# A change to a kernel

A Trainium2 kernel in raw Bass. Each change is traced through the code before it is run; then its result is given, and at the end why.

## The inputs

From the reference program:

~~~python
kernel_name = 'mk_cond_resid_d4_seqx_r2_b9a6c9'
~~~

The reference program's inputs, by name, type and shape:

~~~text
x: float32 [128, 128, 2048]
cond_128: float32 [128, 128]
fside_S_0: float32 [128]
L0_cond_weight: float32 [128, 32, 9]
L0_cond_c_weight: float32 [128, 128]
L1_cond_W0: float32 [128, 128]
L1_cond_b0: float32 [128]
L1_cond_W1: float32 [128, 128]
L1_cond_b1: float32 [128]
L1_cond_W2: float32 [128, 8]
L1_cond_b2: float32 [8]
L1_cond_weight: float32 [8, 128, 128, 1]
L1_cond_bias_k: float32 [8, 128]
L2_cond_W0: float32 [128, 128]
L2_cond_b0: float32 [128]
L2_cond_W1: float32 [128, 128]
L2_cond_b1: float32 [128]
L2_cond_W2: float32 [128, 8]
L2_cond_b2: float32 [8]
L2_cond_weight: float32 [8, 128, 128, 1]
L2_cond_bias_k: float32 [8, 128]
L3_cond_weight: float32 [128, 32, 9]
L3_cond_c_weight: float32 [128, 128]
~~~

## The kernel

This version passes the check below. Parts that the changes do not touch are left out, as marked.

~~~python
import concourse.bass as bass
from concourse import mybir
from contextlib import ExitStack
def cond_resid_kernel(nc: bass.Bass, a, out):
    f32, f32r = mybir.dt.float32, mybir.dt.float32r
    ALU, ACT, AX = mybir.AluOpType, mybir.ActivationFunctionType, mybir.AxisListType
    B, C, L = a["x"].shape
    GROUP = a["W0"].shape[0]
    TAPS = a["W0"].shape[1] // C
    G = C // GROUP
    PH = C // GROUP
    N = L // PH
    BLK = (PH + TAPS - 1) // PH
    HALO = BLK // 2
    K = a["e0"].shape[0]
    KI = K + 1
    DMA = 16
    ODD = 2
# ... lines 19 to 25 left out
    with ctx:
        def sb(name, shape, dt=f32):
            return ctx.enter_context(nc.sbuf_tensor(name, shape, dt))
        def sem(name):
            return ctx.enter_context(nc.semaphore(name))
        x_in = sb("x_in", [C, ODD, L])
        x_ch = sb("x_ch", [C, PH, N])
        x_ph = sb("x_ph", [C, G, N])
        x_hi = sb("x_hi", [C, G, N + 2 * HALO], f32r)
        x_lo = sb("x_lo", [C, G, N + 2 * HALO], f32r)
        x1_ph = sb("x1_ph", [C, G, N])
        x1_ch = sb("x1_ch", [C, PH, N])
        x1_hi = sb("x1_hi", [C, PH, N], f32r)
        x1_lo = sb("x1_lo", [C, PH, N], f32r)
        x3_ch = sb("x3_ch", [C, PH, N])
        x3_ph = sb("x3_ph", [C, G, N])
        x3_hi = sb("x3_hi", [C, G, N + 2 * HALO], f32r)
        x3_lo = sb("x3_lo", [C, G, N + 2 * HALO], f32r)
        x4_ph = sb("x4_ph", [C, G, N])
        x4_ch = sb("x4_ch", [C, PH, N])
        x_out = sb("x_out", [C, ODD, L])
        band = [x_out[:, l, 0:BLK * PH * C].rearrange("r (j g o) -> r j g o", j=BLK * PH, g=G)
                for l in range(2)]
        w_hi = [sb(f"w_hi{l}", [C, BLK, G, C], f32r) for l in range(2)]
        w_lo = [sb(f"w_lo{l}", [C, BLK, G, C], f32r) for l in range(2)]
        expert = [sb(f"expert{l}", [C, KI, C]) for l in range(2)]
        mix = [sb(f"mix{l}", [C, B, KI]) for l in range(2)]
        weighted = sb("weighted", [C, KI, C])
        mixed = [sb(f"mixed{l}", [C, C]) for l in range(2)]
# ... lines 55 to 67 stand in the diff
        ones = sb("ones", [C, C])
        turn = sb("turn", [C, C])
        in_rank = sb("in_rank", [C, GROUP])
        spread_cq = sb("spread_cq", [C, GROUP, PH])
        in_group = sb("in_group", [C, G])
        b2 = sb("b2", [1, 2, K])
        bias_k = sb("bias_k", [K, 2, C])
        top = [sb(f"top{l}", [B, 1]) for l in range(2)]
        total = [sb(f"total{l}", [B, 1]) for l in range(2)]
# ... lines 77 to 85 stand in the diff
        small = spare[:, 0:a["small"].shape[1]]
        columns = iter(range(small.shape[1]))
        def take(width):
            first = [next(columns) for _ in range(width)][0]
            return small[:, first:first + width]
        cond_t, side = take(B), take(1)
# ... lines 92 to 98 stand in the diff
                pair[1][:, 0, :], pair[1][:, 1, :]]
        conv_bank = bank[0:2]
        mid_bank = quad
        m_ps = bank[6][:, 0:C]
# ... lines 103 to 110 stand in the diff
        h1_done = sem("hidden1_in_psum")
        h1_ready = sem("hidden1_in_sbuf")
        h2_done = sem("hidden2_in_psum")
        h2_ready = sem("hidden2_in_sbuf")
        score_done = sem("scores_in_psum")
        top_ready = sem("score_maximum_negated")
# ... lines 117 to 133 stand in the diff
        vec_weighted = sem("expert_vectors_weighted")
        vec_summed = sem("expert_vectors_summed")
        turn_ready = sem("channel_order_matrix_ready")
        bias3_done = sem("x3_bias_by_channel_in_psum")
        bias3_all = sem("x3_bias_by_channel_in_sbuf")
# ... lines 139 to 152 stand in the diff
        mix_ready = sem("mixed_matrices_ready")
        m_done = sem("middle_matrix_in_psum")
        m_ready = sem("middle_matrix_in_sbuf")
# ... lines 156 to 166 left out
        x4_ready = sem("x4_group_evacuated")
        x4_moved = sem("x4_moved_to_channel_rows")
# ... lines 169 to 179 stand in the diff
            def load(b, slot):
                sp.dma_start(x_in[:, slot, :], x_rows[b, :, :, :]).then_inc(x_loaded[slot], DMA)
            def move_x(b):
                for g in range(G):
                    sp.dma_start(x_ph[:, g, :], x_ch[of_group(g), :, :]
                                 ).then_inc(x_moved, DMA)
            def move_x1(b, g):
                sp.wait_ge(x1_ready, G * b + g + 1)
                sp.dma_start(x1_ch[of_group(g), :, :], x1_ph[:, g, :]
                             ).then_inc(x1_moved, DMA)
            def move_x4(b, g):
                if g == 0:
                    wait(sp, x_joined, 2 * b)
                sp.wait_ge(x4_ready, G * b + g + 1)
                sp.dma_start(x4_ch[of_group(g), :, :], x4_ph[:, g, :]
                             ).then_inc(x4_moved, DMA)
            def store(b, slot):
                sp.dma_start(out_rows[b, :, :, :], x_out[:, slot, :]).then_inc(x_stored[slot], DMA)
            def move_x3(b):
                sp.wait_ge(x3_ready, 2 * b + 2)
                for g in range(G):
                    sp.dma_start(x3_ph[:, g, :], x3_ch[of_group(g), :, :]
                                 ).then_inc(x3_moved[g], DMA)
            def step(b, slot, whole=True):
                if whole or b >= 1:
                    move_x3(b - 1)
                move_x1(b, 0)
                if whole or b + 1 < B:
                    move_x(b + 1)
                for g in range(1, G):
                    move_x1(b, g)
                if whole or b + 3 < B:
                    load(b + 3, (slot + 3) % ODD)
                for g in range(G):
                    if g == G - 1 and (whole or b >= 2):
                        store(b - 2, slot)
                    if whole or b >= 1:
                        move_x4(b - 1, g)
            def place_taps(l):
                sp.wait_ge(band_zeroed, l + 1)
                taps = a[f"W{l}"].rearrange("c (k g o) -> c k g o", k=TAPS, g=G)
                for p in range(PH):
# ... lines 222 to 237 stand in the diff
            for b in range(B - 4, B):
                step(b, b % ODD, whole=False)
# ... lines 240 to 244 left out
            sp.wait_ge(x_joined, 2 * B)
            store(B - 1, 1)
            for slot in range(ODD):
                sp.wait_ge(x_stored[slot], DMA * B // ODD)
        @block.gpsimd
        def _(pool):
            pool.memset(band[0][:, :, :, :], 0.0).then_inc(band_zeroed, 1)
            pool.memset(ident[:, :], 0.0).then_inc(zeroed, 1)
            pool.memset(ones[:, :], 1.0).then_inc(zeroed, 1)
            for h in (x_hi, x_lo, x3_hi, x3_lo):
                for edge in (h[:, :, 0:HALO], h[:, :, N + HALO:N + 2 * HALO]):
                    pool.memset(edge.bitcast(f32), 0.0).then_inc(zeroed, 1)
            pool.wait_ge(zeroed, ALL_ZEROED)
            pool.affine_select(out=ident[:, :], in_=ident[:, :], compare_op=ALU.not_equal, fill=1.0,
# ... lines 259 to 264 stand in the diff
                if half == 0:
                    act.wait_ge(x_loaded[slot], DMA * (turn + 1))
                    wait(act, x_moved, DMA * G * b)
                phases = slice(half * PH // 2, (half + 1) * PH // 2)
                nc.scalar.copy(x_ch[:, phases, :],
                               x_in[:, slot, :].rearrange("c (n p) -> c p n", p=PH)[:, phases, :]
                               ).then_inc(x_cut, 1)
            def round_x(b):
                act.wait_ge(x_moved, DMA * G * (b + 1))
                wait(act, conv1_done, G * b)
                nc.scalar.copy(x_hi[:, :, HALO:N + HALO], x_ph[:, :, :]).then_inc(x_hi_ready, 1)
# ... lines 276 to 291 stand in the diff
                                     ).then_inc(h2_ready, 1)
            for l in range(2):
# ... lines 294 to 312 stand in the diff
                    wait(act, x_stored[slot], DMA * turn)
                phases = slice(half * PH // 2, (half + 1) * PH // 2)
                nc.scalar.copy(x_out[:, slot, :].rearrange("c (n p) -> c p n", p=PH)[:, phases, :],
# ... lines 316 to 324 stand in the diff
                    wait(act, x4_moved, DMA * G * b)
                act.wait_ge(conv4_done, G * b + g + 1)
                nc.scalar.activation(x4_ph[:, g, :], conv_bank[g % 2], ACT.Identity,
                                     bias=bias4_now[:, g:g + 1]).then_inc(x4_ready, 1)
            def evacuate_x3(b):
                act.wait_ge(bias3_ready, b + 1)
                for half in range(2):
                    act.wait_ge(mid_done, PH * b + PH // 2 * (half + 1))
                    phases = slice(half * PH // 2, (half + 1) * PH // 2)
                    nc.scalar.activation(x3_ch[:, phases, :], mid_bank[:, phases, :], ACT.Identity,
                                         bias=bias3_now[:, :]).then_inc(x3_ready, 1)
            def step(b, slot, turn, first=False, last=False):
                evacuate_x1(b, 0)
                if not first:
                    join(b - 2, slot, turn - 1, 0)
                evacuate_x1(b, 1)
                if not first:
                    join(b - 2, slot, turn - 1, 1)
                evacuate_x1(b, 2)
                evacuate_x1(b, 3)
                for g in range(G):
                    if not (isinstance(b, int) and b == 0):
                        evacuate_x4(b - 1, g)
                    if g == 0 and not (last and slot == 1):
                        round_x(b + 1)
# ... lines 350 to 361 stand in the diff
            for b in range(B - ODD, B):
                step(b, b % ODD, b // ODD, last=True)
            for half in range(2):
                join(B - 2, 0, B // ODD - 1, half)
            for g in range(G):
                evacuate_x4(B - 1, g)
            for half in range(2):
                join(B - 1, 1, B // ODD - 1, half)
        @block.vector
        def _(dve):
            dve.wait_ge(ident_ready, 1)
            nc.vector.tensor_reduce(in_rank[:, :], ident[:, :].rearrange("p (g c) -> p c g", g=G),
                                    AX.X, ALU.add).then_inc(masks_ready, 1)
            nc.vector.tensor_reduce(in_group[:, :], ident[:, :].rearrange("p (g c) -> p g c", g=G),
                                    AX.X, ALU.add).then_inc(masks_ready, 1)
            dve.wait_ge(masks_ready, 2)
            nc.vector.tensor_copy(spread_cq[:, :, :],
                                  in_rank[:, :].unsqueeze(2).broadcast_to([C, GROUP, PH])
                                  ).then_inc(masks_ready, 1)
            nc.vector.tensor_copy(turn[:, :].rearrange("p (c g) -> p c g", g=G), by_channel(ident[:, :])
                                  ).then_inc(turn_ready, 1)
            for l in range(2):
# ... lines 384 to 462 stand in the diff
                                        mix[l][:, b, :].unsqueeze(2).broadcast_to([C, KI, C]),
                                        ALU.mult).then_inc(weighted_ready, 1)
            def sum_experts(b, l):
                dve.wait_ge(weighted_ready, 2 * b + l + 1)
                if l == 0:
                    to = mixed[0][:, :].rearrange("p (c g) -> p g c", g=G)
                    terms = weighted[:, :, :].rearrange("p k (g c) -> p g c k", g=G)
                else:
                    to, terms = mixed[1][:, :], weighted[:, :, :].rearrange("p k c -> p c k")
                nc.vector.tensor_reduce(to, terms, AX.X, ALU.add).then_inc(mix_ready, 1)
# ... lines 473 to 479 left out
            def low_m(b):
                dve.wait_ge(m_split, 2 * b + 1)
                nc.vector.tensor_tensor(m_lo[:, :], m_t[:, :], m_hi[:, :].bitcast(f32), ALU.subtract
                                        ).then_inc(m_split, 1)
            def set_bias3(b):
                if isinstance(b, int) and b == 0:
                    dve.wait_ge(bias3_all, 1)
                wait(dve, x3_ready, 2 * b)
                nc.vector.tensor_scalar(bias3_now[:, :], bias3_ch[:, bass.ds(b, 1)], 0.0, None, ALU.add
                                        ).then_inc(bias3_ready, 1)
            def split_x1(b):
                dve.wait_ge(x1_moved, DMA * G * (b + 1))
                for q in range(PH + 1):
                    if q < PH:
                        nc.vector.tensor_copy(x1_hi[:, q, :], x1_ch[:, q, :]).then_inc(x1_high, 1)
# ... lines 495 to 499 left out
            def split_x3(b):
                for g in range(G + 1):
                    if g < G:
                        dve.wait_ge(x3_moved[g], DMA * (b + 1))
                        nc.vector.tensor_copy(x3_hi[:, g, HALO:N + HALO], x3_ph[:, g, :]
                                              ).then_inc(x3_high, 1)
                    if g >= 1:
                        dve.wait_ge(x3_high, G * b + g)
                        nc.vector.tensor_tensor(x3_lo[:, g - 1, HALO:N + HALO], x3_ph[:, g - 1, :],
                                                x3_hi[:, g - 1, HALO:N + HALO].bitcast(f32),
                                                ALU.subtract).then_inc(x3_split, 1)
            def set_bias4(b):
                wait(dve, x4_ready, G * b)
                nc.vector.tensor_scalar(bias4_now[:, :], bias4[:, :, b], 0.0, None, ALU.add
                                        ).then_inc(bias4_ready, 1)
            def step(b, last=False):
                copy_m(b)
                if not last:
                    weight_experts(b + 1, 0)
                high_m(b)
                if not last:
                    sum_experts(b + 1, 0)
                low_m(b)
                split_x3(b - 1)
                if not last:
                    weight_experts(b + 1, 1)
                set_bias3(b)
                if not last:
# ... lines 528 to 561 stand in the diff
            step(B - 1, last=True)
            split_x3(B - 1)
        @block.tensor
        def _(pe):
            pe.wait_ge(small_loaded, DMA)
            for l in range(2):
                nc.tensor.matmul(bank[l][:, 0:B], w0[l][:, :], cond_t[:, :], start=True, stop=True
                                 ).then_inc(h1_done, 1)
            for l in range(2):
                nc.tensor.matmul(bank[6 + l][:, 0:B], cw[l][:, :], cond_t[:, :], start=True, stop=True
                                 ).then_inc(ctx_done, 1)
            for l in range(2):
# ... lines 574 to 579 stand in the diff
                pe.wait_ge(h2_ready, l + 1)
# ... lines 581 to 615 stand in the diff
                    for w, x in ((w_hi, hi), (w_hi, lo), (w_lo, hi)):
                        mm = nc.tensor.matmul(conv_bank[g % 2], w[l][:, m, g, :], x[:, g, m:m + N],
                                              start=(m == 0 and x is hi and w is w_hi),
# ... lines 619 to 626 stand in the diff
                        pe.wait_ge(x1_ready, g + 3)
                    elif not isinstance(b, int) or b >= 2:
                        pe.wait_ge(x4_ready, G * (b - 2) + g + 3)
                    conv(0, g, x_hi, x_lo, conv1_done)
            def conv4(b, after_x4=False):
                for g in range(G):
# ... lines 633 to 637 left out
                    else:
                        pe.wait_ge(x1_ready, G * (b + 1) + g + 3)
                    conv(1, g, x3_hi, x3_lo, conv4_done)
            def middle_matrix(b):
                pe.wait_ge(mix_ready, 2 * b + 2)
                wait(pe, m_ready, b)
                nc.tensor.matmul(m_ps, mixed[0][:, :], mixed[1][:, :], start=True, stop=True
                                 ).then_inc(m_done, 1)
            def middle(b):
                wait(pe, x3_ready, 2 * b)
# ... lines 648 to 654 left out
            def step(b):
                middle_matrix(b)
# ... lines 657 to 683 stand in the diff
                step(b)
            conv4(B - 1, after_x4=True)
def kernel(**inputs):
# ... lines 687 to 693 left out
    laid = {
# ... lines 695 to 697 left out
        "e0_t": v["L1_cond_weight"][..., 0].transpose(0, 2, 1),
# ... lines 699 to 718 left out
~~~

## The check

Each version is built for the chip and then run in the instruction-level simulator with its race detector on. The run must end, and the outputs must be finite and agree with the reference within bounds. A version can fail by a data race, a semaphore race, a deadlock, NaN or inf, wrong values, a read of memory that it has not written, or a refusal by the build. The simulator fills memory that was never written with NaN and refuses most reads of bytes that still belong to an earlier tile.

## Change 1, to the kernel above

~~~diff
--- before.py
+++ after.py
@@ -55,13 +55,15 @@
         m_t = sb("m_t", [C, C])
         m_hi = sb("m_hi", [C, C], f32r)
         m_lo = sb("m_lo", [C, C], f32r)
-        bias1 = sb("bias1", [C, B])
+        att_saved = [nc.dram_tensor(f"att_saved{l}", [B, KI], f32).ap() for l in range(2)]
+        bias1_ch = sb("bias1_ch", [C, B])
+        bias1 = sb("bias1", [C, G, B])
+        bias1_now = sb("bias1_now", [C, G])
         bias_l = [sb(f"bias_l{l}", [C, B]) for l in range(2)]
         bias4_ch = sb("bias4_ch", [C, B])
         bias4 = sb("bias4", [C, G, B])
         bias3 = sb("bias3", [C, B])
         bias3_ch = sb("bias3_ch", [C, B])
-        carried = sb("carried", [C, B])
         bias3_now = sb("bias3_now", [C, 1])
         bias4_now = sb("bias4_now", [C, G])
         ident = sb("ident", [C, C])
@@ -77,9 +79,6 @@
         share = [sb(f"share{l}", [B, 1]) for l in range(2)]
         att = [sb(f"att{l}", [B, KI]) for l in range(2)]
         att_t = [sb(f"att_t{l}", [K, B]) for l in range(2)]
-        att_diag = [t[0:B, :, :].rearrange("p g n -> p (g n)")[:, 0:B * KI] for t in (x1_ch, x4_ch)]
-        expert_t = x3_ph[:, :, :].rearrange("p g n -> p (g n)")[:, 0:K * C].rearrange(
-            "p (k c) -> p k c", k=K)
         vec_part = x3_ch[:, :, :].rearrange("p q n -> p (q n)")[:, 0:B * K].rearrange(
             "p (b k) -> p b k", k=K)
         spare = x3_ph[:, G // 2:, :].rearrange("p g n -> p (g n)")
@@ -92,7 +91,7 @@
         w0, w1, cw, w2, b0, b1 = ([take(width) for l in range(2)] for width in (C, C, C, K, 1, 1))
         spare = x3_ch[:, PH // 2:, :].rearrange("p q n -> p (q n)")
         h1, h2 = ([spare[:, (2 * n + l) * B:(2 * n + l + 1) * B] for l in range(2)] for n in range(2))
-        bias4_g = x4_ph[:, 0, 0:G * B].rearrange("p (g b) -> p g b", g=G)
+        bias1_g, bias4_g = (x4_ph[:, n, 0:G * B].rearrange("p (g b) -> p g b", g=G) for n in range(2))
         pair = [ctx.enter_context(nc.psum_tensor(f"pair{n}", [C, 2, N], f32)) for n in range(2)]
         quad = ctx.enter_context(nc.psum_tensor("quad", [C, PH, N], f32))
         bank = [pair[0][:, 0, :], pair[0][:, 1, :], *(quad[:, n, :] for n in range(PH)),
@@ -103,8 +102,7 @@
         vec_ps = pair[1][:, :, 0:K // 2 * B]
         small_loaded = sem("small_operands_loaded")
         rows_loaded = sem("b2_and_bias_k_loaded")
-        experts_loaded = sem("experts_loaded")
-        expert_t_loaded = sem("transposed_experts_loaded")
+        experts_loaded = [sem(f"experts{l}_loaded") for l in range(2)]
         taps_placed = [sem(f"conv_taps_placed{l}") for l in range(2)]
         zeroed = sem("ident_ones_halos_filled")
         ident_ready = sem("identity_ready")
@@ -117,17 +115,18 @@
         exp_ready = sem("exponentials_ready")
         share_ready = sem("one_over_their_sum")
         att_ready = sem("attention_ready")
-        diag_ready = sem("attention_on_diagonal")
+        att_stored = [sem(f"attention{l}_in_dram") for l in range(2)]
+        mix_loaded = [sem(f"attention{l}_on_all_partitions") for l in range(2)]
         att_t_done = sem("attention_transposed_in_psum")
         att_t_ready = sem("attention_transposed_in_sbuf")
-        mix_done = sem("mix_third_in_psum")
-        mix_copied = sem("mix_third_in_sbuf")
         bias_l_done = sem("layer_bias_in_psum")
         bias_l_ready = sem("layer_bias_in_sbuf")
         ctx_done = sem("context_in_psum")
         ctx_ready = sem("context_bias_in_sbuf")
         masks_ready = sem("spread_and_group_masks")
-        bias4_g_ready = sem("bias4_masked_by_group")
+        masked_ready = sem("bias1_and_bias4_masked_by_group")
+        bias1_done = sem("bias1_in_psum")
+        bias1_all = sem("bias1_in_sbuf")
         bias4_done = sem("bias4_in_psum")
         bias4_all = sem("bias4_in_sbuf")
         vec_done = sem("expert_vectors_in_psum")
@@ -139,14 +138,23 @@
         eye_ready = sem("identity_expert_written")
         band_zeroed = sem("band_zeroed")
         band_ready = sem("band_with_residual")
-        w_hi_ready = sem("conv_weights_high")
-        w_lo_ready = sem("conv_weights_low")
+        w_hi_ready = sem("conv1_weights_high")
+        w_lo_ready = sem("conv1_weights_low_first_columns")
+        w_lo_rest = sem("conv1_weights_low_other_columns")
+        band4_ready = sem("conv4_band_with_residual")
+        w4_hi_ready = sem("conv4_weights_high")
+        w4_lo_ready = sem("conv4_weights_low")
         weighted_ready = sem("experts_weighted")
         x_loaded = [sem(f"x_loaded{n}") for n in range(ODD)]
         x_cut = sem("x_half_cut_in_phases")
+        x_cut_rest = sem("second_half_of_first_x_cut")
         x_moved = sem("x_moved_to_phase_rows")
         x_hi_ready = sem("x_high_ready")
         x_lo_ready = sem("x_low_ready")
+        x_hi_first = sem("x_high_group_of_first_batch_ready")
+        x_lo_first = sem("x_low_group_of_first_batch_ready")
+        x_lo_second = sem("x_low_group_of_second_batch_ready")
+        bias1_ready = sem("bias1_ready")
         conv1_done = sem("conv1_group_done")
         x1_ready = sem("x1_group_evacuated")
         x1_moved = sem("x1_moved_to_channel_rows")
@@ -169,11 +177,17 @@
         x_joined = sem("x_out_half_joined")
         x_stored = [sem(f"x_stored{n}") for n in range(ODD)]
         ALL_ZEROED = 2 + 4 * 2
-        THIRDS = 3
-        THIRD = B * KI // THIRDS
         def wait(eng, s, value):
             if not (isinstance(value, int) and value <= 0):
                 eng.wait_ge(s, value)
+        def residual_of(l, q):
+            same = ident[:, :].rearrange("r (o q) -> r q o", q=PH)[:, q, :]
+            return (band[l][:, PH * HALO + PH - 1 - q, :, :],
+                    same.unsqueeze(1).broadcast_to([C, G, GROUP]))
+        def columns_of(l, q):
+            return (band[l][:, PH - 1 - q:PH * (BLK - 1) + PH - q:PH, :, :],
+                    *(w[l][:, :, :, :].rearrange("r m g (o q) -> r q m g o", q=PH)[:, q]
+                      for w in (w_hi, w_lo)))
         block = ctx.enter_context(nc.Block())
         @block.sync
         def _(sp):
@@ -222,16 +236,38 @@
                     rows, first = slice(p, PH * (GROUP - 1) + p + 1, PH), PH - 1 - p
                     sp.dma_start(band[l][rows, first:first + TAPS, :, :], taps
                                  ).then_inc(taps_placed[l], DMA)
+            def load_experts(l):
+                sp.dma_start(expert[l][:, 0:K, :], a[f"e{l}"].rearrange("k r c -> r k c")
+                             ).then_inc(experts_loaded[l], DMA)
             load(0, 0)
             place_taps(0)
-            sp.wait_ge(x_cut, 2)
+            sp.wait_ge(x_cut, 1)
+            sp.wait_ge(x_cut_rest, 1)
             move_x(0)
-            sp.dma_start(expert_t, a["e0_t"].rearrange("k r c -> r k c")).then_inc(expert_t_loaded, DMA)
+            load_experts(1)
+            sp.wait_ge(eye_ready, 4)
+            for l in range(2):
+                sp.wait_ge(att_ready, l + 1)
+                sp.dma_start(att_saved[l], att[l][:, :]).then_inc(att_stored[l], DMA)
             load(1, 1)
+            load_experts(0)
+            for l in (1, 0):
+                sp.wait_ge(att_stored[l], DMA)
+                sp.dma_start(mix[l][:, :, :], att_saved[l].unsqueeze(0).broadcast_to([C, B, KI])
+                             ).then_inc(mix_loaded[l], DMA)
             place_taps(1)
             load(2, 0)
-            for b in range(2):
-                step(b, b, whole=False)
+            move_x1(0, 0)
+            move_x1(0, 1)
+            sp.wait_ge(x_cut, 3)
+            move_x(1)
+            for g in range(G // 2, G):
+                move_x1(0, g)
+            sp.wait_ge(x_cut, 3)
+            load(3, 1)
+            sp.wait_ge(x_lo_second, G // 2)
+            sp.wait_ge(x_lo_ready, G // 2)
+            step(1, 1, whole=False)
             with sp.Fori(1, (B - 4) // 2) as i:
                 for odd in range(ODD):
                     step(2 * i + odd, odd)
@@ -259,6 +295,29 @@
                                base=0, pattern=[[-1, C]], channel_multiplier=1
                                ).then_inc(ident_ready, 1)
             pool.memset(band[1][:, :, :, :], 0.0).then_inc(band_zeroed, 1)
+            pool.wait_ge(w_hi_ready, PH)
+            for q in range(PH // 2, PH):
+                whole, high, low = columns_of(0, q)
+                nc.gpsimd.tensor_tensor(low, whole, high.bitcast(f32), ALU.subtract
+                                        ).then_inc(w_lo_rest, 1)
+            pool.wait_ge(taps_placed[1], DMA * PH)
+            for q in range(PH):
+                column, same = residual_of(1, q)
+                nc.gpsimd.tensor_tensor(column, column, same, ALU.add).then_inc(band4_ready, 1)
+            pool.wait_ge(band4_ready, PH)
+            for q in range(PH):
+                whole, high, low = columns_of(1, q)
+                nc.gpsimd.tensor_copy(high, whole).then_inc(w4_hi_ready, 1)
+            for g in range(G // 2):
+                pool.wait_ge(x_hi_first, G + 1)
+                nc.gpsimd.tensor_tensor(x_lo[:, g, HALO:N + HALO], x_ph[:, g, :],
+                                        x_hi[:, g, HALO:N + HALO].bitcast(f32), ALU.subtract
+                                        ).then_inc(x_lo_second, 1)
+            for q in range(PH):
+                whole, high, low = columns_of(1, q)
+                pool.wait_ge(w4_hi_ready, PH)
+                nc.gpsimd.tensor_tensor(low, whole, high.bitcast(f32), ALU.subtract
+                                        ).then_inc(w4_lo_ready, 1)
         @block.scalar
         def _(act):
             def cut(b, slot, turn, half):
@@ -276,16 +335,12 @@
             act.dma_start(small, a["small"]).then_inc(small_loaded, DMA)
             act.dma_start(b2[:, :, :], a["b2"]).then_inc(rows_loaded, DMA)
             act.dma_start(bias_k[:, :, :], a["bias_k"]).then_inc(rows_loaded, DMA)
-            for l in range(2):
-                act.dma_start(expert[l][:, 0:K, :], a[f"e{l}"].rearrange("k r c -> r k c")
-                              ).then_inc(experts_loaded, DMA)
-            for half in range(2):
-                cut(0, 0, 0, half)
             act.wait_ge(small_loaded, DMA)
             for l in range(2):
                 act.wait_ge(h1_done, l + 1)
                 nc.scalar.activation(h1[l][:, :], bank[l][:, 0:B], ACT.Gelu, bias=b0[l][:, :]
                                      ).then_inc(h1_ready, 1)
+            cut(0, 0, 0, 0)
             for l in range(2):
                 act.wait_ge(h2_done, l + 1)
                 nc.scalar.activation(h2[l][:, :], bank[2 + l][:, 0:B], ACT.Gelu, bias=b1[l][:, :]
@@ -294,19 +349,18 @@
                 act.wait_ge(top_ready, l + 1)
                 nc.scalar.activation(att[l][:, 0:K], bank[4 + l][0:B, 0:K], ACT.Exp, bias=top[l][:, :],
                                      accum_out=total[l][:, :]).then_inc(exp_ready, 1)
+            act.wait_ge(bias1_done, 1)
+            nc.scalar.copy(bias1[:, :, :].rearrange("p g b -> p (g b)"), bank[6][:, 0:G * B]
+                           ).then_inc(bias1_all, 1)
+            act.wait_ge(x_moved, DMA * G)
+            for g in range(G):
+                nc.scalar.copy(x_hi[:, g, HALO:N + HALO], x_ph[:, g, :]).then_inc(x_hi_first, 1)
+            for l in range(2):
+                act.wait_ge(bias_l_done, l + 1)
+                nc.scalar.copy(bias_l[l][:, :], bank[2 + l][:, 0:B]).then_inc(bias_l_ready, 1)
             act.wait_ge(bias4_done, 1)
             nc.scalar.copy(bias4[:, :, :].rearrange("p g b -> p (g b)"), bank[7][:, 0:G * B]
                            ).then_inc(bias4_all, 1)
-            round_x(0)
-            for l in range(2):
-                for n in range(THIRDS):
-                    act.wait_ge(mix_done, THIRDS * l + n + 1)
-                    nc.scalar.copy(
-                        mix[l][:, :, :].rearrange("p b k -> p (b k)")[:, n * THIRD:(n + 1) * THIRD],
-                        bank[2 + n][:, 0:THIRD]).then_inc(mix_copied, 1)
-            for l in range(2):
-                act.wait_ge(bias_l_done, l + 1)
-                nc.scalar.copy(bias_l[l][:, :], bank[l][:, 0:B]).then_inc(bias_l_ready, 1)
             def join(b, slot, turn, half):
                 if half == 0:
                     act.wait_ge(x4_moved, DMA * G * (b + 1))
@@ -316,9 +370,11 @@
                                x4_ch[:, phases, :]).then_inc(x_joined, 1)
             def evacuate_x1(b, g):
                 if g == 0:
+                    act.wait_ge(bias1_ready, b + 1)
                     wait(act, x1_moved, DMA * G * b)
                 act.wait_ge(conv1_done, G * b + g + 1)
-                nc.scalar.copy(x1_ph[:, g, :], conv_bank[g % 2]).then_inc(x1_ready, 1)
+                nc.scalar.activation(x1_ph[:, g, :], conv_bank[g % 2], ACT.Identity,
+                                     bias=bias1_now[:, g:g + 1]).then_inc(x1_ready, 1)
             def evacuate_x4(b, g):
                 if g == 0:
                     act.wait_ge(bias4_ready, b + 1)
@@ -350,12 +406,26 @@
                     if not last and g in (1, 2):
                         cut(b + 2, slot, turn + 1, g - 1)
                 evacuate_x3(b)
+            evacuate_x1(0, 0)
+            cut(1, 1, 0, 0)
+            evacuate_x1(0, 1)
+            cut(1, 1, 0, 1)
+            evacuate_x1(0, 2)
+            evacuate_x1(0, 3)
+            act.wait_ge(x_moved, DMA * G * 2)
             for half in range(2):
-                cut(1, 1, 0, half)
-            for b in range(2 * ODD):
+                groups = slice(half * G // 2, (half + 1) * G // 2)
+                nc.scalar.copy(x_hi[:, groups, HALO:N + HALO], x_ph[:, groups, :]
+                               ).then_inc(x_hi_first, 1)
+            for half in range(2):
+                cut(2, 0, 1, half)
+            evacuate_x3(0)
+            for b in range(1, 2 * ODD):
                 step(b, b % ODD, b // ODD, first=(b < 2))
                 if b == 1:
-                    act.wait_ge(w_lo_ready, 2 * PH)
+                    act.wait_ge(w_lo_ready, PH // 2)
+                    act.wait_ge(w_lo_rest, PH // 2)
+                    act.wait_ge(w4_lo_ready, PH)
             with act.Fori(2, B // ODD - 1) as i:
                 for odd in range(ODD):
                     step(ODD * i + odd, odd, i)
@@ -384,79 +454,80 @@
                 nc.vector.tensor_copy(expert[l][:, K, :], ident[:, :]).then_inc(eye_ready, 1)
                 nc.vector.memset(att[l][:, K:KI], 1.0).then_inc(eye_ready, 1)
             dve.wait_ge(small_loaded, DMA)
-            for l, to in enumerate((bias1, bias4_ch)):
+            for l, to in enumerate((bias1_ch, bias4_ch)):
                 dve.wait_ge(ctx_done, l + 1)
                 nc.vector.tensor_scalar(to[:, :], bank[6 + l][:, 0:B], side[:, :], None, ALU.add
                                         ).then_inc(ctx_ready, 1)
-            dve.wait_ge(ctx_ready, 2)
-            nc.vector.tensor_tensor(bias4_g, bias4_ch[:, :].unsqueeze(1).broadcast_to([C, G, B]),
-                                    in_group[:, :].unsqueeze(2).broadcast_to([C, G, B]), ALU.mult
-                                    ).then_inc(bias4_g_ready, 1)
-            def low_x(b):
-                dve.wait_ge(x_hi_ready, b + 1)
-                nc.vector.tensor_tensor(x_lo[:, :, HALO:N + HALO], x_ph[:, :, :],
-                                        x_hi[:, :, HALO:N + HALO].bitcast(f32), ALU.subtract
-                                        ).then_inc(x_lo_ready, 1)
-            def add_residual(l):
-                dve.wait_ge(taps_placed[l], DMA * PH)
-                for q in range(PH):
-                    column = band[l][:, PH * HALO + PH - 1 - q, :, :]
-                    same = ident[:, :].rearrange("r (o q) -> r q o", q=PH)[:, q, :]
-                    nc.vector.tensor_tensor(column, column,
-                                            same.unsqueeze(1).broadcast_to([C, G, GROUP]), ALU.add
-                                            ).then_inc(band_ready, 1)
-            def columns_of(l, q):
-                return (band[l][:, PH - 1 - q:PH * (BLK - 1) + PH - q:PH, :, :],
-                        *(w[l][:, :, :, :].rearrange("r m g (o q) -> r q m g o", q=PH)[:, q]
-                          for w in (w_hi, w_lo)))
-            def high_weights(l):
-                dve.wait_ge(band_ready, PH * (l + 1))
-                for q in range(PH):
-                    whole, high, _ = columns_of(l, q)
-                    nc.vector.tensor_copy(high, whole).then_inc(w_hi_ready, 1)
-            def low_weights(l):
-                dve.wait_ge(w_hi_ready, PH * (l + 1))
-                for q in range(PH):
-                    whole, high, low = columns_of(l, q)
-                    nc.vector.tensor_tensor(low, whole, high.bitcast(f32), ALU.subtract
-                                            ).then_inc(w_lo_ready, 1)
-            add_residual(0)
-            for l in range(2):
-                dve.wait_ge(score_done, l + 1)
-                nc.vector.tensor_reduce(top[l][:, :], bank[4 + l][0:B, 0:K], AX.X, ALU.max, negate=True
-                                        ).then_inc(top_ready, 1)
-            high_weights(0)
-            for l in range(2):
+            for l, (of, to) in enumerate(((bias1_ch, bias1_g), (bias4_ch, bias4_g))):
+                dve.wait_ge(ctx_ready, l + 1)
+                nc.vector.tensor_tensor(to, of[:, :].unsqueeze(1).broadcast_to([C, G, B]),
+                                        in_group[:, :].unsqueeze(2).broadcast_to([C, G, B]), ALU.mult
+                                        ).then_inc(masked_ready, 1)
+            dve.wait_ge(x_loaded[0], DMA)
+            nc.vector.tensor_copy(x_ch[:, PH // 2:, :],
+                                  x_in[:, 0, :].rearrange("c (n p) -> c p n", p=PH)[:, PH // 2:, :]
+                                  ).then_inc(x_cut_rest, 1)
+            dve.wait_ge(taps_placed[0], DMA * PH)
+            for q in range(PH):
+                column, same = residual_of(0, q)
+                nc.vector.tensor_tensor(column, column, same, ALU.add).then_inc(band_ready, 1)
+            def high_weights(q):
+                dve.wait_ge(band_ready, PH)
+                whole, high, _ = columns_of(0, q)
+                nc.vector.tensor_copy(high, whole).then_inc(w_hi_ready, 1)
+            def normalize(l):
                 dve.wait_ge(exp_ready, l + 1)
                 nc.vector.reciprocal(share[l][:, :], total[l][:, :]).then_inc(share_ready, 1)
                 dve.wait_ge(share_ready, l + 1)
                 nc.vector.tensor_scalar(att[l][:, 0:K], att[l][:, 0:K], share[l][:, :], None, ALU.mult
                                         ).then_inc(att_ready, 1)
-                dve.wait_ge(att_ready, l + 1)
-                dve.wait_ge(eye_ready, 4)
-                nc.vector.tensor_tensor(att_diag[l].rearrange("p (b k) -> p b k", k=KI),
-                                        att[l][:, :].unsqueeze(1).broadcast_to([B, B, KI]),
-                                        ident[0:B, 0:B].unsqueeze(2).broadcast_to([B, B, KI]), ALU.mult
-                                        ).then_inc(diag_ready, 1)
-            low_weights(0)
+            high_weights(0)
+            for l in range(2):
+                dve.wait_ge(score_done, l + 1)
+                nc.vector.tensor_reduce(top[l][:, :], bank[4 + l][0:B, 0:K], AX.X, ALU.max, negate=True
+                                        ).then_inc(top_ready, 1)
+            high_weights(1)
+            high_weights(2)
+            for l in range(2):
+                normalize(l)
+            high_weights(3)
+            for q in range(PH // 2):
+                dve.wait_ge(w_hi_ready, PH)
+                whole, high, low = columns_of(0, q)
+                nc.vector.tensor_tensor(low, whole, high.bitcast(f32), ALU.subtract
+                                        ).then_inc(w_lo_ready, 1)
             for l in range(2):
                 dve.wait_ge(att_t_done, l + 1)
-                nc.vector.tensor_copy(att_t[l][:, :], bank[l][0:K, 0:B]).then_inc(att_t_ready, 1)
-            def carry_bias(l):
-                of, to = ((bias1, carried), (carried, bias3))[l]
-                dve.wait_ge(vec_done, l + 1)
+                nc.vector.tensor_copy(att_t[l][:, :], bank[2 + l][0:K, 0:B]).then_inc(att_t_ready, 1)
+            dve.wait_ge(bias1_all, 1)
+            nc.vector.tensor_copy(bias1_now[:, :], bias1[:, :, 0]).then_inc(bias1_ready, 1)
+            for g in range(G):
+                dve.wait_ge(x_hi_first, g + 1)
+                nc.vector.tensor_tensor(x_lo[:, g, HALO:N + HALO], x_ph[:, g, :],
+                                        x_hi[:, g, HALO:N + HALO].bitcast(f32), ALU.subtract
+                                        ).then_inc(x_lo_first, 1)
+            def low_x(b):
+                dve.wait_ge(x_hi_ready, b - 1)
+                nc.vector.tensor_tensor(x_lo[:, :, HALO:N + HALO], x_ph[:, :, :],
+                                        x_hi[:, :, HALO:N + HALO].bitcast(f32), ALU.subtract
+                                        ).then_inc(x_lo_ready, 1)
+            def set_bias1(b):
+                wait(dve, x1_ready, G * b)
+                nc.vector.tensor_scalar(bias1_now[:, :], bias1[:, :, b], 0.0, None, ALU.add
+                                        ).then_inc(bias1_ready, 1)
+            def sum_biases():
+                dve.wait_ge(vec_done, 1)
                 for h in range(2):
                     ks = slice(h * K // 2, (h + 1) * K // 2)
-                    nc.vector.tensor_tensor(vec_part[:, :, ks], mix[l][:, :, ks],
+                    nc.vector.tensor_tensor(vec_part[:, :, ks], mix[1][:, :, ks],
                                             vec_ps[:, h, :].rearrange("p (k b) -> p b k", b=B),
                                             ALU.mult).then_inc(vec_weighted, 1)
-                dve.wait_ge(vec_weighted, 2 * l + 2)
-                nc.vector.tensor_reduce(to[:, :], vec_part, AX.X, ALU.add).then_inc(vec_summed, 1)
-                dve.wait_ge(vec_summed, 3 * l + 1)
-                nc.vector.tensor_tensor(to[:, :], to[:, :], of[:, :], ALU.add).then_inc(vec_summed, 1)
-                dve.wait_ge(vec_summed, 3 * l + 2)
-                nc.vector.tensor_tensor(to[:, :], to[:, :], bias_l[l][:, :], ALU.add
-                                        ).then_inc(vec_summed, 1)
+                dve.wait_ge(vec_weighted, 2)
+                nc.vector.tensor_reduce(bias3[:, :], vec_part, AX.X, ALU.add).then_inc(vec_summed, 1)
+                for l in range(2):
+                    dve.wait_ge(vec_summed, l + 1)
+                    nc.vector.tensor_tensor(bias3[:, :], bias3[:, :], bias_l[l][:, :], ALU.add
+                                            ).then_inc(vec_summed, 1)
             def weight_experts(b, l):
                 wait(dve, mix_ready, 2 * b + l)
                 nc.vector.tensor_tensor(weighted[:, :, :], expert[l][:, :, :],
@@ -528,34 +599,36 @@
                     sum_experts(b + 1, 1)
                 split_x1(b)
                 if not last:
+                    set_bias1(b + 1)
                     low_x(b + 1)
                 set_bias4(b)
-            low_x(0)
-            dve.wait_ge(mix_copied, 2 * THIRDS)
-            dve.wait_ge(bias4_all, 1)
             dve.wait_ge(bias_l_ready, 2)
-            dve.wait_ge(experts_loaded, 2 * DMA)
+            dve.wait_ge(mix_loaded[1], DMA)
+            sum_biases()
+            dve.wait_ge(mix_loaded[0], DMA)
+            dve.wait_ge(experts_loaded[0], DMA)
             weight_experts(0, 0)
-            carry_bias(0)
             sum_experts(0, 0)
+            dve.wait_ge(experts_loaded[1], DMA)
             weight_experts(0, 1)
             sum_experts(0, 1)
-            carry_bias(1)
             copy_m(0)
-            weight_experts(1, 0)
             high_m(0)
-            sum_experts(1, 0)
             low_m(0)
-            weight_experts(1, 1)
-            sum_experts(1, 1)
             dve.wait_ge(bias3_done, 1)
             nc.vector.tensor_copy(bias3_ch[:, :], bank[7][:, 0:B]).then_inc(bias3_all, 1)
             set_bias3(0)
             split_x1(0)
-            low_x(1)
-            add_residual(1)
-            high_weights(1)
-            low_weights(1)
+            set_bias1(1)
+            dve.wait_ge(x_hi_first, G + 2)
+            for g in range(G // 2, G):
+                nc.vector.tensor_tensor(x_lo[:, g, HALO:N + HALO], x_ph[:, g, :],
+                                        x_hi[:, g, HALO:N + HALO].bitcast(f32), ALU.subtract
+                                        ).then_inc(x_lo_ready, 1)
+            for l in range(2):
+                weight_experts(1, l)
+                sum_experts(1, l)
+            dve.wait_ge(bias4_all, 1)
             set_bias4(0)
             with dve.Fori(1, B - 1) as b:
                 step(b)
@@ -574,6 +647,13 @@
                 pe.wait_ge(h1_ready, l + 1)
                 nc.tensor.matmul(bank[2 + l][:, 0:B], w1[l][:, :], h1[l][:, :], start=True, stop=True
                                  ).then_inc(h2_done, 1)
+            def spread_bias(masked, to, done):
+                nc.tensor.matmul(to[:, 0:G * B], spread_cq[:, :, :].rearrange("p c q -> p (c q)"),
+                                 masked.rearrange("p g b -> p (g b)"), start=True, stop=True
+                                 ).then_inc(done, 1)
+            pe.wait_ge(masks_ready, 3)
+            pe.wait_ge(masked_ready, 2)
+            spread_bias(bias1_g, bank[6], bias1_done)
             pe.wait_ge(ident_ready, 1)
             pe.wait_ge(rows_loaded, 2 * DMA)
             for l in range(2):
@@ -581,35 +661,19 @@
                 nc.tensor.matmul(bank[4 + l][0:B, 0:K], h2[l][:, :], w2[l][:, :], start=True, stop=False)
                 nc.tensor.matmul(bank[4 + l][0:B, 0:K], ones[0:1, 0:B], b2[:, l, :], start=False,
                                  stop=True).then_inc(score_done, 1)
-            pe.wait_ge(bias4_g_ready, 1)
-            pe.wait_ge(masks_ready, 3)
-            nc.tensor.matmul(bank[7][:, 0:G * B], spread_cq[:, :, :].rearrange("p c q -> p (c q)"),
-                             bias4_g.rearrange("p g b -> p (g b)"), start=True, stop=True
-                             ).then_inc(bias4_done, 1)
-            for l in range(2):
-                pe.wait_ge(h1_ready, l + 1)
+            spread_bias(bias4_g, bank[7], bias4_done)
+            for l in range(2):
                 pe.wait_ge(att_ready, l + 1)
-                nc.tensor.transpose(bank[l][0:K, 0:B], att[l][:, 0:K], ident[0:B, 0:B]
+                nc.tensor.transpose(bank[2 + l][0:K, 0:B], att[l][:, 0:K], ident[0:B, 0:B]
                                     ).then_inc(att_t_done, 1)
             for l in range(2):
-                pe.wait_ge(diag_ready, l + 1)
-                for n in range(THIRDS):
-                    if l == 0:
-                        pe.wait_ge(exp_ready, 2)
-                    else:
-                        pe.wait_ge(mix_copied, n + 1)
-                    nc.tensor.matmul(bank[2 + n][:, 0:THIRD], ones[0:B, :],
-                                     att_diag[l][:, n * THIRD:(n + 1) * THIRD], start=True, stop=True
-                                     ).then_inc(mix_done, 1)
-            for l in range(2):
                 pe.wait_ge(att_t_ready, l + 1)
-                nc.tensor.matmul(bank[l][:, 0:B], bias_k[:, l, :], att_t[l][:, :], start=True,
+                nc.tensor.matmul(bank[2 + l][:, 0:B], bias_k[:, l, :], att_t[l][:, :], start=True,
                                  stop=True).then_inc(bias_l_done, 1)
-            def expert_vectors(l):
-                w, vector = ((expert_t, bias1), (expert[1], carried))[l]
+            def expert_vectors():
                 for k in range(K):
                     mm = nc.tensor.matmul(vec_ps[:, k // (K // 2), k % (K // 2) * B:][:, 0:B],
-                                          w[:, k, :], vector[:, :], start=True, stop=True)
+                                          expert[1][:, k, :], bias_l[0][:, :], start=True, stop=True)
                 mm.then_inc(vec_done, 1)
             def conv(l, g, hi, lo, done):
                 for m in range(BLK):
@@ -619,8 +683,16 @@
                                               stop=(m == BLK - 1 and w is w_lo))
                 mm.then_inc(done, 1)
             def conv1(b, groups=range(G)):
-                pe.wait_ge(x_lo_ready, b + 1)
+                if not isinstance(b, int):
+                    pe.wait_ge(x_lo_ready, b + 1)
                 for g in groups:
+                    if isinstance(b, int) and b == 0:
+                        pe.wait_ge(x_lo_first, g + 1)
+                    if isinstance(b, int) and b == 1:
+                        if g < G // 2:
+                            pe.wait_ge(x_lo_second, g + 1)
+                        else:
+                            pe.wait_ge(x_lo_ready, g - G // 2 + 1)
                     if g >= 2:
                         pe.wait_ge(x1_ready, G * b + g - 1)
                     elif isinstance(b, int) and b == 1:
@@ -657,27 +729,25 @@
                 conv1(b)
                 conv4(b - 1)
                 middle(b)
+            pe.wait_ge(w_lo_ready, PH // 2)
+            pe.wait_ge(w_lo_rest, PH // 2)
+            conv1(0, range(1))
+            pe.wait_ge(bias1_all, 1)
             pe.wait_ge(bias4_all, 1)
-            pe.wait_ge(expert_t_loaded, DMA)
-            expert_vectors(0)
-            pe.wait_ge(bias_l_ready, 2)
-            pe.wait_ge(w_lo_ready, PH)
-            conv1(0, range(G // 2))
+            pe.wait_ge(bias_l_ready, 1)
+            pe.wait_ge(experts_loaded[1], DMA)
+            expert_vectors()
+            conv1(0, range(1, G))
+            pe.wait_ge(vec_weighted, 2)
+            middle_matrix(0)
             pe.wait_ge(vec_summed, 3)
-            pe.wait_ge(experts_loaded, 2 * DMA)
-            expert_vectors(1)
-            conv1(0, range(G // 2, G))
-            pe.wait_ge(vec_weighted, 4)
-            middle_matrix(0)
-            pe.wait_ge(vec_summed, 6)
             pe.wait_ge(turn_ready, 1)
             nc.tensor.matmul(bank[7][:, 0:B], turn[:, :], bias3[:, :], start=True,
                              stop=True).then_inc(bias3_done, 1)
-            pe.wait_ge(mix_copied, 2 * THIRDS)
             middle(0)
+            conv1(1)
             middle_matrix(1)
-            conv1(1)
-            pe.wait_ge(w_lo_ready, 2 * PH)
+            pe.wait_ge(w4_lo_ready, PH)
             conv4(0)
             middle(1)
             with pe.Fori(2, B) as b:
~~~

### Trace

1. The hunks, in order.
 - Buffers: DRAM `att_saved`; `bias1_ch`, `bias1` [C,G,B] and `bias1_now`. `carried`, `att_diag` and `expert_t` go. `bias1_g` and `bias4_g` take x4_ph groups 0 and 1.
 - Semaphores: `x_cut_rest`, `x_hi_first`, `x_lo_first`, `x_lo_second`, `w_lo_rest`, `w4_*`, and per-layer `experts_loaded`, `att_stored` and `mix_loaded`.
 - SP: attention goes through DRAM; the first batch's step is written out.
 - Pool: part of the w_lo columns, the whole conv4 band, and x_lo groups 0 and 1 of batch 1.
 - ACT: bias1 added at evacuation, x_hi of batch 0 by group, prologue reordered.
 - DVE: half of the first cut, x_lo of batch 0 by group, one `sum_biases`.
 - PE: banks 2 and 3 for att_t and bias_l, bias1 in bank 6, conv1 waits by group.

2. Attention path. DVE memsets `att[l][:, K:KI]` and increments eye_ready; `normalize` increments att_ready. SP waits `eye_ready, 4` and `att_ready, l + 1` before the store, then `att_stored[l], DMA` before the broadcast read. The Trainium skill's DMA page says only the full increment of 16 shows that data landed; each semaphore has one DMA in flight and the wait is 16. DVE waits mix_loaded[1] before `sum_biases` and mix_loaded[0] before `weight_experts(0, 0)`. The path is ordered.

3. PSUM. Is bank 6 free for bias1? DVE's context read precedes ctx_ready and then masked_ready 2, which PE awaits. Vec_ps covers banks 6 and 7; PE waits bias1_all and bias4_all first. Transposes go to banks 2 and 3 after h2_ready 2; the bias_l matmuls follow att_t_ready. `middle(0)` overwrites banks 2 to 5 after vec_summed 3, and DVE waited bias_l_ready 2 before that. `m_ps` in bank 6 follows vec_weighted 2. No conflict remains.

4. Pool operands are all SBUF: band, ident, w and x views with at most three free dimensions. `low` for q=2,3 waits w_hi_ready 4. The residual waits taps_placed[1] 64, the copies wait band4_ready 4, the lows wait w4_hi_ready 4. PE waits w_lo_ready 2 and w_lo_rest 2 before conv1(0), and w4_lo_ready 4 before conv4(0). ACT waits all three before join(0) overwrites band[0]. These close.

5. Counts of x_cut: cut(0,half 0) gives 1, DVE gives x_cut_rest 1, and cut(1) gives 3. SP awaits 1 plus 1 before move_x(0), and 3 before move_x(1). load(3,1) overwrites x_in slot 1 after 3. cut(2) waits x_moved 128. DVE's read of x_in slot 0 ends before load(2,0), by x_cut_rest. Consistent.

6. Counts of x_lo_ready: DVE gives 2 for batch 1, and low_x(2) gives 3 after x_hi_ready 1, which round_x(2) supplies. conv1(2) waits 3. conv1(1) waits x_lo_second 1, 2 and then x_lo_ready 1, 2. Batch 7, say, waits 8, which low_x(7) supplies. Before step(1), whose move_x(2) overwrites x_ph, SP waits x_lo_second 2 and x_lo_ready 2. That transfer is protected.

7. Is move_x(1) protected in the same way against batch 0's readers of x_ph? G is 4. The write is four DMAs, `sp.dma_start(x_ph[:, g, :], x_ch[of_group(g), :, :]`, g=0..3, with no wait inside. The readers are ACT's x_hi_first copies and DVE's four subtractions, each `x_lo[:, g, ...], x_ph[:, g, :]`, incrementing x_lo_first to 1, 2, 3, 4.

8. The waits in front of it are `move_x1(0, 0)` (x1_ready 1), `move_x1(0, 1)` (x1_ready 2) and x_cut 3. ACT's copies precede its evacuations on its FIFO, so that reader is ordered. For DVE: x1_ready 2 is evacuate_x1(0,1), which waits conv1_done 2 and bias1_ready 1. conv1_done 2 is PE's conv for g=1, which waits `x_lo_first, g + 1`, so 2. Groups 0 and 1 are covered; groups 2 and 3 need x_lo_first 3 and 4.

9. Could another edge cover groups 2 and 3? x_cut 3 comes from ACT after evacuate_x1(0,1). Before it ACT waited bias1_done, x_moved 64, bias_l_done, bias4_done, conv1_done 2, bias1_ready 1 and x_loaded[1]. DVE issues bias1_ready 1 immediately before the x_lo loop, so it precedes the reads. bias_l_done rests on att_t_ready, also before the loop.

10. Between conv1(0) g=0 and g=1, PE waits bias1_all, bias4_all, bias_l_ready 1 and experts_loaded[1]; none comes from DVE after the loop. vec_weighted, which does follow it, is awaited only after all of conv1(0). SP's earlier waits on att_ready, att_stored and band_zeroed carry nothing later from DVE either. PE awaits x_lo_first 3 only at g=2, after conv1_done 2 has already been raised.

11. So the DVE reads of x_ph[:,2,:] and x_ph[:,3,:] and move_x(1)'s DMA writes to those bytes have no chain between them. The old prologue's conv1(0) waited x_lo_ready 1, one instruction over all groups, so x1_ready 1 covered every read; splitting by group removed that cover. In time the reads probably finish well ahead, because expert_vectors and a convolution lie between, so the values would likely be right. The order is still only timing.

12. Remaining places. Batch 1's x_hi writes follow conv1_done 4 by evacuate_x1(0,3), so PE and DVE have finished with x_hi. Pool's x_lo writes wait x_hi_first 5; DVE's wait 6. set_bias1(1) waits x1_ready 4 before replacing bias1_now. No cycle appears: move_x1(0,2) needs conv1(0,2), which needs x1_ready 1 and x_lo_first 3, both independent of move_x(1). middle(0) needs x1_moved 64, and SP reaches it after x_cut 3.

13. Weighing: attention, PSUM, weights and progress all close on named waits. The one open pair is DVE's subtractions for groups 2 and 3 of batch 0 against move_x(1). A detector that follows semaphore order should report it; one that only sees overlap in time might not. The forecast is a data race.

Verdict before the run: it fails with a data race (chance of passing: 24 in 100).

### Result

The version failed with a data race.

~~~text
RaceCondition: Single-core race (core 0)
WRITE(x_ph) without proper synchronization with prior op READ(x_ph) which is DVE instruction #35, but this WRITE is only synchronized with DVE instructions through #34. The current op is SDMA packets on HWDGE queue of SP (qSPDynamicHW) engines 0,1,2,3,4,5,6,7,8,9,10,11,12,13,14,15 (#25 on engine 0).
Prior Instruction I-864 : DVE TensorTensor wait:S[x_high_group_of_first_batch_ready]>=3 out=[dt.float32r@x_lo_set+1029:[[2056, 128], [1, 512]]] in=[dt.float32@x_ph_set+1024:[[2048, 128], [1, 512]], dt.float32@x_hi_set+1029:[[2056, 128], [1, 512]]] op=AluOpType.subtract  update:S[x_low_group_of_first_batch_ready]++1
Current Instruction I-89 :  SP DMACopy out=[dt.float32@x_ph_set+1024:[[2048, 128], [1, 1], [1, 512]]] in=[dt.float32@x_ch_set+4096:[[8192, 32], [512, 4], [1, 512]]] queue=qSPDynamicHW mode=Copy oob_is_err=True cce_op=AluOpType.bypass single_packet=False ant_dge_precooked=False  update:S[x_moved_to_phase_rows]+=16
~~~

## Trying a fix

Steps 7 to 11 found this. The write at `x_ph` +1024 is group 2 of `move_x(1)`; DVE #35, waiting `x_high_group_of_first_batch_ready` >= 3, is batch 0's group 2 subtraction, and SP is synchronized only through #34. SP must await `x_lo_first` 4, which also covers group 3.

~~~diff
--- before.py
+++ after.py
@@ -261,4 +261,5 @@
             move_x1(0, 1)
             sp.wait_ge(x_cut, 3)
+            sp.wait_ge(x_lo_first, G)
             move_x(1)
             for g in range(G // 2, G):
~~~

DVE raises `x_lo_first` once per group, so `G` counts all four reads before the first DMA of `move_x(1)`. No cycle follows: those subtractions need batch 0's `x_hi_first`, `bias1_all` and `att_t_done`, none of which rests on `move_x(1)`. The semaphore has no later increments. Batch 2's transfer already has its waits. The remaining risk is a second fault that this early stop hid, in the reordered prologue or the loops. Chance of passing: 85 in 100.

The patched version passed the check.

The pass confirms that all four `x_lo_first` increments close the reported race; the patched version was not run on a chip. The patch cures the fault. "SP must await `x_lo_first` 4" is too strong: placing `move_x(1)` after `move_x1(0, 3)` would order the same reads through `x1_ready` 4. Some possible overlap is given up: the transfers of groups 0 and 1 now also wait for the last two subtractions, and `move_x1(0, 2)`, whose `x1_ready` 3 already rested on the third, now also waits for the fourth.

## Why change 1 failed

A wait orders only the work that its chain of increments reaches; the Trainium skill's architecture overview says that engines run in parallel and synchronize only through semaphores. Before the change, `conv1` waited `x_lo_ready, b + 1` on one subtraction over all groups, so `x1_ready` 1 covered every read. A chip has the same missing order and could subtract batch 1 data; whether the reads would lose there was not run.

The trace in hindsight. Steps 8 to 10 decided it. One slip stands in step 8: evacuate_x1(0,1) "waits conv1_done 2 and bias1_ready 1" is false. `bias1_ready` is awaited only under `if g == 0`, so g=1 waits `conv1_done` 2 alone; ACT's queue order keeps the conclusion. The first run settles step 13's doubt: the detector follows semaphore order. The patched version's pass shows that the check finds no fault in the points closed in steps 2 to 6 and 12.

To carry over. When one instruction over all groups is split into per-group increments, recheck each later overwrite of its source and each use or overwrite of its result: a wait that stood for the whole instruction may now prove only the first groups.
